# A change to a kernel

A Trainium2 kernel in raw Bass. Each change is traced through the code before it is run; then its result is given, and at the end why.

## The inputs

From the reference program:

~~~python
kernel_name = 'mk_prb_d2_jaxref_r4_de5c35'
~~~

The reference program's inputs, by name, type and shape:

~~~text
L0_attn_x: float32 [8, 512, 256]
L0_attn_Wq: float32 [256, 1024]
L0_attn_Wk: float32 [256, 1024]
L0_attn_Wv: float32 [256, 1024]
L0_attn_Wproj: float32 [1024, 256]
L0_attn_q_rms_w: float32 [64]
L0_attn_k_rms_w: float32 [64]
L0_attn_omega: float32 [16]
L0_attn_u: float32 [16, 64]
L0_ffn_gate_w: float32 [32, 256]
L0_ffn_gate_b: float32 [32]
L0_ffn_w1: float32 [32, 257, 1024]
L0_ffn_w2: float32 [32, 1025, 256]
L1_attn_W_K: float32 [256, 256]
L1_attn_W_V: float32 [256, 256]
L1_attn_W1: float32 [64, 256]
L1_attn_W2: float32 [256, 64]
L1_attn_m1: float32 [64, 256]
L1_attn_m2: float32 [256, 64]
L1_ffn_router_w: float32 [16, 256]
L1_ffn_router_b: float32 [16]
L1_ffn_w1: float32 [1024, 256]
L1_ffn_b1: float32 [1024]
L1_ffn_w2: float32 [256, 1024]
L1_ffn_b2: float32 [256]
~~~

## The kernel

This version passes the check below. Parts that the changes do not touch are left out, as marked.

~~~python
import math
from collections import namedtuple
from contextlib import ExitStack
import concourse.bass as bass
import concourse.mybir as mybir
F32 = mybir.dt.float32
F32R = mybir.dt.float32r
U32 = mybir.dt.uint32
ALU = mybir.AluOpType
ACT = mybir.ActivationFunctionType
AX = mybir.AxisListType
P = 128
# ... lines 13 to 15 left out
class Signal:
    def __init__(self, ctx, nc, name, per, unit=1):
        self.per, self.unit = per, unit
        self.sem = ctx.enter_context(nc.semaphore(name))
    def at(self, turn, n=None):
        n = self.per if n is None else n
        return max(turn * (self.per * self.unit) + n * self.unit, 0)
# ... lines 23 to 25 left out
        self.sem = ctx.enter_context(nc.semaphore(name))
# ... lines 27 to 30 left out
def share(nc, ctx, name, *sets):
# ... lines 32 to 36 left out
    ctx.enter_context(nc.sbuf_tensor(name, [P, most], F32))
# ... lines 38 to 41 left out
def build(nc, t, out):
    x_in = t["L0_attn_x"]
    B, T, C = x_in.shape
    NT = T // P
    KC = C // P
    H, D = t["L0_attn_u"].shape
    HP = H // 2
    E = t["L0_ffn_gate_w"].shape[0]
    F = t["L0_ffn_w1"].shape[2]
# ... lines 51 to 55 left out
    GRP = P // E
# ... lines 57 to 63 left out
    with ExitStack() as whole:
        def sb_in(ctx):
            return lambda name, shape, dt=F32: ctx.enter_context(nc.sbuf_tensor(name, shape, dt))
        def banks(ctx, n, name):
            return [ctx.enter_context(nc.psum_tensor(f"{name}{i}", [P, 512], F32)) for i in range(n)]
        sb = sb_in(whole)
        ident = sb("ident", [P, P])
# ... lines 71 to 73 left out
        with ExitStack() as ctx, nc.Block() as block:
            s_zero = ctx.enter_context(nc.semaphore("s_zero"))
            @block.gpsimd
            def _(eng):
                eng.memset(ident[:, :], 0.0).then_inc(s_zero, 1)
                eng.memset(half[:, :], -0.5)
                eng.wait_ge(s_zero, 1)
                eng.affine_select(out=ident[:, :], in_=ident[:, :], compare_op=ALU.not_equal, fill=1.0,
                                  base=0, pattern=[[-1, P]], channel_multiplier=1)
        g = dict(nc=nc, B=B, T=T, C=C, NT=NT, KC=KC, H=H, D=D, HP=HP, E=E, F=F, NB=NB, HC=HC, M1=M1, TOPK=TOPK, GRP=GRP,
                 sb_in=sb_in, banks=banks, ident=ident, merged=merged, half=half, carrier=carrier,
# ... lines 85 to 90 left out
def attention_constants(g, ctx):
    KC, HP, NT, T, C, H, D = (g[k] for k in ("KC", "HP", "NT", "T", "C", "H", "D"))
# ... lines 93 to 105 left out
    return dict(
# ... lines 107 to 114 left out
        qaug=sb("qaug", [P, T], F32R),
# ... lines 116 to 133 left out
def route_tokens(nc, t, g):
    B, T, C, NT, KC, E, H, D = (g[k] for k in ("B", "T", "C", "NT", "KC", "E", "H", "D"))
    ident, merged, half = g["ident"], g["merged"], g["half"]
# ... lines 137 to 139 left out
    c_hi, c_lo, qaug, kaug, ag, tok, bias2 = (g[k] for k in ("c_hi", "c_lo", "qaug", "kaug", "ag", "tok", "bias2"))
    slopes = alibi_slopes(H)
    SLOTS = 3
    with ExitStack() as ctx:
# ... lines 144 to 179 left out
        bT, bL, bP, bM = (rt[0:2], rt[2:4]), rt[4], rt[5], rt[6]
# ... lines 181 to 200 left out
        with nc.Block() as block:
            @block.sync
            def _(eng):
                def get(b):
                    eng.dma_start(x[b % SLOTS][:, :, :], t["L0_attn_x"][b].rearrange("(n p) c -> p n c", p=P)).then_inc(load[b % SLOTS].sem, 16)
                get(0)
                eng.dma_start(gate_in[:, :], t["L0_ffn_gate_w"]).then_inc(gate_load.sem, 16)
                eng.dma_start(gate_b[:, :], t["L0_ffn_gate_b"].unsqueeze(1)).then_inc(gate_load.sem, 16)
                get(1)
                get(2)
# ... lines 211 to 218 left out
                for b in range(B):
                    put(b)
                    if b + 3 < B:
                        eng.wait_ge(xn_done.sem, xn_done.at(b))
                        get(b + 3)
# ... lines 224 to 230 left out
            def _(eng):
                eng.wait_ge(gate_load.sem, gate_load.at(0))
                for k in range(KC):
                    m = eng.transpose(bP[:, k * E:(k + 1) * E], gate_in[:, k * P:(k + 1) * P], ident[0:E, 0:E])
                m.then_inc(gate_t.sem, 1)
                def turn_x(b):
                    eng.wait_ge(lo_done.sem, lo_done.at(b - 2))
                    eng.wait_ge(xn_done.sem, xn_done.at(b))
                    for k in range(KC):
                        for n in range(NT):
                            m = eng.transpose(bT[b % 2][k][:, n * P:(n + 1) * P], xn[b % SLOTS][:, n, k * P:(k + 1) * P], ident[:, :])
                        m.then_inc(pe_xT.sem, 1)
                def gate(b):
# ... lines 244 to 247 left out
                    for k in range(KC):
                        eng.wait_ge(lo_done.sem, lo_done.at(b, k + 1))
                        for w, a in ((gT_hi, x_lo), (gT_lo, x_hi), (gT_hi, x_hi)):
                            m = eng.matmul(bL[0:E, :], w[:, k, :], a[:, k, :], start=start,
                                           stop=(k == KC - 1 and w is gT_hi and a is x_hi))
                            start = False
                    m.then_inc(pe_gate.sem, 1)
                def turn_pick(b):
                    eng.wait_ge(pick_done.sem, pick_done.at(b))
                    eng.wait_ge(pickT_done.sem, pickT_done.at(b - 1))
                    for n in range(NT):
                        m = eng.transpose(bP[:, n * E:(n + 1) * E], pick[:, b % 2, n * P:(n + 1) * P], ident[0:E, 0:E])
# ... lines 260 to 279 left out
            def _(eng):
# ... lines 281 to 286 left out
                for rows in (slice(0, D), slice(D, P)):
                    for i, name in enumerate(("L0_attn_q_rms_w", "L0_attn_k_rms_w")):
                        eng.dma_start(qk_w[rows, i:i + 1], t[name].unsqueeze(1)).then_inc(qk_load.sem, 16)
# ... lines 290 to 299 left out
                def split_high(b):
# ... lines 301 to 304 left out
                    for k in range(KC):
                        eng.wait_ge(pe_xT.sem, pe_xT.at(b, k + 1))
                        eng.activation(x_hi[:, k, :], bT[b % 2][k][:, :], ACT.Copy).then_inc(hi_done.sem, 1)
# ... lines 308 to 318 left out
                def copy_pick(b):
                    eng.wait_ge(pe_merged.sem, pe_merged.at(b - 1))
                    eng.wait_ge(pe_pickT.sem, pe_pickT.at(b))
                    eng.activation(pickT[:, :, :], bP[:, 0:NT * E].rearrange("p (n e) -> p n e", n=NT), ACT.Copy).then_inc(pickT_done.sem, 1)
                def copy_merged(b):
                    eng.wait_ge(pe_merged.sem, pe_merged.at(b))
                    eng.activation(merged[:, :, :, b],
                                   bM[:, 0:KC * E].rearrange("p (k e) -> p k e", k=KC), ACT.Copy).then_inc(merged_done.sem, 1)
                def split_weights(i, k):
                    eng.wait_ge(w_load.sem, w_load.at(0))
                    eng.activation(w_hi[:, k, :, i * P:(i + 1) * P],
                                   raw_w[:, k, i, :].rearrange("p (h n) -> p h n", n=P), ACT.Copy).then_inc(w_hi_done.sem, 1)
# ... lines 331 to 353 left out
            def _(eng):
# ... lines 355 to 379 left out
                for i, h in enumerate(range(0, P, D)):
                    rows = qaug32[h:h + D, :]
                    eng.wait_ge(aug_set.sem, aug_set.at(0, 1 + 2 * i))
                    eng.affine_select(out=rows, in_=rows, compare_op=ALU.is_ge, fill=1.0, base=1, pattern=[[0, T]],
                                      channel_multiplier=-1).then_inc(aug_set.sem, 1)
                    eng.wait_ge(aug_set.sem, aug_set.at(0, 2 + 2 * i))
                    eng.affine_select(out=rows, in_=rows, compare_op=ALU.is_ge, fill=0.0, base=3, pattern=[[0, T]],
# ... lines 387 to 399 left out
            def _(eng):
# ... lines 401 to 464 left out
                def finish_omega():
# ... lines 466 to 474 left out
                    eng.tensor_copy(qaug[:, :], qaug32[:, :])
                moments(0)
                eng.wait_ge(gate_t.sem, gate_t.at(0))
                grid = bP[:, 0:KC * E].rearrange("p (k e) -> p k e", k=KC)
# ... lines 479 to 500 left out
def attend(nc, t, out, g):
    B, T, C, NT, KC, H, D, HP, E, F, GRP = (g[k] for k in (
        "B", "T", "C", "NT", "KC", "H", "D", "HP", "E", "F", "GRP"))
    merged, eo_d = g["merged"], g["eo_d"]
    FW = F // GRP
    NF = FW // P
    NTURN = B * HP
# ... lines 508 to 510 left out
    ident = g["ident"]
# ... lines 512 to 514 left out
    xT_hi, xT_lo, qaug, kaug, ag, tok, bias2 = (g[k] for k in ("c_hi", "c_lo", "qaug", "kaug", "ag", "tok", "bias2"))
    off = [P * c * (c + 1) // 2 for c in range(NT + 1)]
# ... lines 517 to 519 left out
    with ExitStack() as ctx:
# ... lines 521 to 533 left out
        qT = sb("qT", [P, T])
        kT = sb("kT", [P, T])
        scores, hidden = share(
            nc, ctx, "area_p",
            tuple((f"prob{u}{h}", [P, off[NT]], F32) for u in range(2) for h in range(2)) + (
                ("probT0", [P, off[NT]], F32), ("probT1", [P, off[NT]], F32), ("v", [P, 3, NT, P], F32)),
            (("hT_hi", [P, HC, T], F32R), ("hT_lo", [P, HC, T], F32R), ("mem", [M1 + 1, T], F32)))
        prob = [[scores[f"prob{u}{h}"] for h in range(2)] for u in range(2)]
        probT = [scores[f"probT{h}"] for h in range(2)]
        v = scores["v"]
# ... lines 544 to 546 left out
        area_y = sb("area_y", [P, HP * T])
        yT = area_y[:, :].rearrange("p (h n) -> p h n", h=HP)
# ... lines 549 to 552 left out
        area_w1 = sb("area_w1", [P, KC * F])
        w1 = area_w1[:, :].rearrange("p (k f) -> p k f", k=KC)
        bias1 = sb("bias1", [P, FW])
        area_w2 = sb("area_w2", [P, GRP * NF * C])
        w2 = area_w2[:, :].rearrange("p (j c) -> p j c", j=GRP * NF)
        hid = sb("hid", [P, 2, FW])
        hidT = sb("hidT", [P, NF, P])
# ... lines 560 to 571 stand in the diff
        w1_load, w2_load, eo_store = ev("w1_load", 1, 16), ev("w2_load", 1, 16), ev("eo_store", 1, 16)
        bias1_load, bias2_load, biased = ev("bias1_load", GRP, 16), ev("bias2_load", 1, 16), ev("biased", 1)
        pe_q, pe_t, pe_s, pe_y, pe_o = ev("pe_q", NT), ev("pe_t", 3), ev("pe_s", 8), ev("pe_y", 1), ev("pe_o", 4)
        pe_p0, pe_p1 = ev("pe_p0", 3), ev("pe_p1", 3)
        pe_h, pe_hT, pe_eo = ev("pe_h", 1), ev("pe_hT", 1), ev("pe_eo", 1)
        raw_A, squared, r0_done, gate_exp = ev("raw_A", NT - 1), ev("squared", 1), ev("r0_done", 2), ev("gate_exp", 2)
        kT_done, kaug_done, exp_done = ev("kT_done", 1), ev("kaug_done", 1), ev("p_exp", 8)
        pt0_A, pt1_A, y_done, hid_done = ev("pt0_A", 2), ev("pt1_A", 2), ev("y_done", 1), ev("hid_done", 1)
        raw_D, ssd, newton, norm_done = ev("raw_D", 1), ev("ssd", 2), ev("newton", 3), ev("norm_done", 1)
        gate_in, gate_g, qT_done, maxed = ev("gate_in", 2), ev("gate_g", 1), ev("qT_done", 1), ev("maxed", 8)
        rec_done, p_done, pt0_D, pt1_D = ev("rec_done", 2), ev("p_done", 2), ev("pt0_D", 1), ev("pt1_D", 1)
        o_done, hidT_done, eo_done = ev("o_done", 4), ev("hidT_done", 1), ev("eo_done", 1)
# ... lines 584 to 586 left out
        prep_hi, prep_done, spread_set, prepared = ev("prep_hi", 1), ev("prep_done", 1), ev("spread_set", 4), ev("prepared", 1)
        def begins_in(s):
            return 2 * (s // 4) + s % 4 if s < NTURN and s % 4 < 2 else None
        def ends_in(s):
            return 2 * (s // 4) + s % 4 - 2 if s < NTURN and s % 4 >= 2 else None
# ... lines 592 to 607 left out
        def filled(n):
            dst, width, srcs = jobs[n]
            rows, cols = dst[0].shape[0], width * len(srcs or (0,) * KC)
            view = bQ[n % 2][0:rows, 0:cols]
            return view.rearrange("p (a b) -> p a b", b=dst[0].shape[2]) if len(dst[0].shape) == 3 else view
        jobs_at = {(NTURN - 2, 0): (0, 1), (NTURN - 2, 1): (2, 3), (NTURN - 2, 2): (4,), (NTURN - 2, 3): (5,),
                   (NTURN - 1, 0): (6,), (NTURN - 1, 1): (7,), (NTURN - 1, 2): (8,), (NTURN - 1, 3): (9,),
                   (NTURN, 0): (10,), (NTURN, 1): (11,)}
        second = second_layer(nc, t, out, dict(
            g, ctx=ctx, up_hi=up_hi, up_lo=up_lo, downT_hi=downT_hi, downT_lo=downT_lo, readT_hi=readT_hi, readT_lo=readT_lo,
            spread=spread, shutT=shutT, rT=rT, number=number, area_raw=area_raw, area_sq=area_sq, hidden=hidden,
            area_y=area_y, area_w1=area_w1, area_w2=area_w2, bF=bS[0:2], bR=bS[2], bU=bQ, bD=bR[0:2], bMem=bR[2],
            x1_stored=xr_store, prepared=prepared))
        with nc.Block() as block:
            @block.sync
            def _(eng):
                def load_xT(b):
                    eng.wait_ge(pe_q.sem, pe_q.at((b - 1) * HP - 1))
                    eng.dma_start(xT_hi[:, b % 2, :, :].bitcast(F32), xnT_hi_d[b]).then_inc(xT_load[b % 2].sem, 16)
                    eng.dma_start(xT_lo[:, b % 2, :, :].bitcast(F32), xnT_lo_d[b]).then_inc(xT_load[b % 2].sem, 16)
                def load_w1(m):
# ... lines 629 to 631 left out
                    for j in range(GRP):
                        eng.dma_start(bias1[j * E:(j + 1) * E, :], t["L0_ffn_w1"][m, C, j * FW:(j + 1) * FW].partition_broadcast(E)).then_inc(
                            bias1_load.sem, 16)
                def load_w2(m):
                    eng.wait_ge(pe_eo.sem, pe_eo.at(m - 1))
                    eng.dma_start(w2[:, :, :], t["L0_ffn_w2"][m, 0:F, :].rearrange("(j p) c -> p j c", p=P)).then_inc(w2_load.sem, 16)
                    eng.wait_ge(eo_done.sem, eo_done.at(m - 1))
                    eng.dma_start(bias2[0:E, :], t["L0_ffn_w2"][m, F, :].partition_broadcast(E)).then_inc(bias2_load.sem, 16)
                def store_eo(m):
                    eng.wait_ge(eo_done.sem, eo_done.at(m))
# ... lines 642 to 657 left out
                for s in range(NTURN + 1):
                    b = s // HP
                    if begins_in(s) is not None and begins_in(s) + 1 < E:
# ... lines 661 to 672 left out
                    if ends_in(s) is not None:
                        store_eo(ends_in(s))
                        if ends_in(s) + 1 < E:
                            load_w2(ends_in(s) + 1)
# ... lines 677 to 688 left out
            def _(eng):
                def project(j, n):
                    if n == 0:
                        eng.wait_ge(xT_load[(j // HP) % 2].sem, xT_load[(j // HP) % 2].at(j // HP // 2 - 1))
                        eng.wait_ge(raw_A.sem, raw_A.at(j - 1, 2))
                    elif n == 1:
                        eng.wait_ge(raw_A.sem, raw_A.at(j - 1, 3))
                    elif n == 2:
                        eng.wait_ge(raw_D.sem, raw_D.at(j))
                    else:
                        eng.wait_ge(raw_A.sem, raw_A.at(j, 1))
                    start = True
                    for k in range(KC):
                        for a, w in ((xT_lo, w_hi), (xT_hi, w_lo), (xT_hi, w_hi)):
                            m = eng.matmul(bQ[n % 2][:, 0:W], a[:, (j // HP) % 2, k, n * P:(n + 1) * P], w[:, k, j % HP, :],
                                           start=start, stop=(k == KC - 1 and a is xT_hi and w is w_hi))
                            start = False
                    m.then_inc(pe_q.sem, 1)
                def scores(c):
# ... lines 708 to 738 stand in the diff
                        m = eng.transpose(bR[0][:, n * P:(n + 1) * P], qkn[:, n, 0:P], ident[:, :])
                    m.then_inc(pe_t.sem, 1)
                def turn_k(j):
                    for n in range(NT):
                        m = eng.transpose(bR[1][:, n * P:(n + 1) * P], qkn[:, n, P:2 * P], ident[:, :])
# ... lines 744 to 750 stand in the diff
                def turn_p(s, h, i):
                    chunks, pe_p = ((0,), (1,), (2, 3))[i], (pe_p0, pe_p1)[h]
# ... lines 753 to 776 stand in the diff
                        for h in range(2):
                            m = eng.matmul(bY[h * D:(h + 1) * D, kc * P:T], v[:, s % 3, kc, h * D:(h + 1) * D],
# ... lines 779 to 785 stand in the diff
                        for j in range(GRP):
                            p = eng.matmul(bX[j * E:(j + 1) * E, 0:FW], tok[:, k, :], w1[:, k, j * FW:(j + 1) * FW],
# ... lines 788 to 800 stand in the diff
                        for j in range(GRP):
                            p = eng.matmul(bX[j * E:(j + 1) * E, 0:C], hidT[:, f, j * E:(j + 1) * E],
                                           w2[:, j * NF + f, :], start=(f == 0), stop=(f == NF - 1))
                    p.then_inc(pe_eo.sem, 1)
                def output(b, n):
                    if n == 0:
                        eng.wait_ge(y_done.sem, y_done.at(b * HP + HP - 1))
# ... lines 808 to 811 left out
                    else:
                        eng.wait_ge(prep_done.sem, prep_done.at(len(jobs) - 1))
                    for h in range(HP):
                        m = eng.matmul(bQ[n % 2][:, 0:C], yT[:, h, n * P:(n + 1) * P], w_proj[:, h, :],
                                       start=(h == 0), stop=(h == HP - 1))
                    m.then_inc(pe_o.sem, 1)
                def prepare(s, slot):
                    for n in jobs_at.get((s, slot), ()):
                        dst, width, srcs = jobs[n]
                        if n == 0:
                            eng.wait_ge(g["l1_load"], 9 * 16)
                            eng.wait_ge(raw_A.sem, raw_A.at(NTURN - 1))
                        eng.wait_ge(prep_done.sem, prep_done.at(n - 2))
                        if srcs is None:
                            for k in range(KC):
                                for kk in range(KC):
                                    m = eng.matmul(bQ[n % 2][:, k * M1:(k + 1) * M1], wk[:, kk, k * P:(k + 1) * P],
                                                   m1T[:, kk, :], start=(kk == 0), stop=(kk == KC - 1))
                        else:
                            for i, src in enumerate(srcs):
                                rows, cols = src.shape
                                m = eng.transpose(bQ[n % 2][0:cols, i * width:(i + 1) * width], src, ident[0:rows, 0:rows])
                        m.then_inc(pe_prep.sem, 1)
                for j in range(2):
                    for n in range(NT):
                        project(j, n)
                turn_q(0)
                turn_k(0)
                turn_aug(0)
                for s in range(NTURN + 1):
                    if s < NTURN:
# ... lines 843 to 878 stand in the diff
                    if s + 2 < NTURN:
                        project(s + 2, 3)
                    prepare(s, 3)
                    if 0 < s < NTURN and s % HP == 0:
                        for n in range(NT):
                            output(s // HP - 1, n)
                second.tensor(eng, lambda n: output(B - 1, n))
            @block.scalar
            def _(eng):
                eng.preload_act_table_set("natural_log_exp_and_others")
                def take_raw(j, n):
                    eng.wait_ge(pe_q.sem, pe_q.at(j, n + 1))
                    if n == 1:
                        eng.wait_ge(v_done.sem, v_done.at(j - 2))
                        eng.wait_ge(norm_done.sem, norm_done.at(j - 2))
                        eng.wait_ge(gate_in.sem, gate_in.at(j - 2))
                    eng.activation(raw[:, j % 2, n, :], bQ[n % 2][:, 0:W], ACT.Copy).then_inc(raw_A.sem, 1)
                def square(j):
                    eng.wait_ge(raw_A.sem, raw_A.at(j))
                    eng.wait_ge(raw_D.sem, raw_D.at(j))
                    eng.wait_ge(ssd.sem, ssd.at(j - 1, 1))
                    eng.activation(sq[:, :, :], raw[:, j % 2, :, 0:2 * P], ACT.Square).then_inc(squared.sem, 1)
                def rsqrt(j):
                    eng.wait_ge(ssd.sem, ssd.at(j))
                    eng.activation(lnv[:, :], ss[:, :], ACT.Ln).then_inc(r0_done.sem, 1)
                    eng.wait_ge(newton.sem, newton.at(j - 1))
                    eng.wait_ge(r0_done.sem, r0_done.at(j, 1))
                    eng.activation(r0[:, :], lnv[:, :], ACT.Exp, scale=-0.5).then_inc(r0_done.sem, 1)
# ... lines 907 to 912 left out
                def copy_k(j):
                    eng.wait_ge(pe_s.sem, pe_s.at(j - 1))
                    eng.wait_ge(pe_t.sem, pe_t.at(j, 2))
                    eng.activation(kT[:, :], bR[1][:, :], ACT.Copy).then_inc(kT_done.sem, 1)
                def copy_aug(j):
                    eng.wait_ge(pe_t.sem, pe_t.at(j, 3))
                    eng.activation(kaug[0:AG, :], bR[2][0:AG, :], ACT.Copy).then_inc(kaug_done.sem, 1)
                def exps(s, c):
                    if c == NT - 1:
                        eng.wait_ge(rec_done.sem, rec_done.at(s - 1))
                    for h in range(2):
                        i = order.index((c, h))
                        eng.wait_ge(maxed.sem, maxed.at(s, i + 1))
                        sl = prob[s % 2][h][:, off[c]:off[c + 1]]
                        eng.activation(sl, sl, ACT.Exp, scale=-1.0, bias=low[:, i:i + 1],
                                       accum_out=den[:, i:i + 1]).then_inc(exp_done.sem, 1)
                def copy_p(s, h, i):
                    pe_p, done = (pe_p0, pe_p1)[h], (pt0_A, pt1_A)[h]
                    if h == 0 and i == 0:
# ... lines 932 to 938 stand in the diff
                    eng.activation(yT[:, s % HP, :], bY[:, :], ACT.Copy).then_inc(y_done.sem, 1)
                def gelu(pair):
                    eng.wait_ge(biased.sem, biased.at(2 * pair + 1))
                    eng.activation(hid[:, :, :], hid[:, :, :], ACT.Gelu).then_inc(hid_done.sem, 1)
                    eng.preload_act_table_set("natural_log_exp_and_others")
                def prepare(s, slot):
                    for n in jobs_at.get((s, slot), ()):
                        if n in wide:
                            eng.wait_ge(pe_prep.sem, pe_prep.at(n))
                            eng.activation(jobs[n][0][0], filled(n), ACT.Copy).then_inc(prep_hi.sem, 1)
                for j in range(2):
                    for n in range(1, NT):
                        take_raw(j, n)
                    if j == 0:
                        square(0)
                        rsqrt(0)
                        gate(0)
                copy_k(0)
                copy_aug(0)
# ... lines 958 to 992 stand in the diff
                    if s + 2 < NTURN:
                        take_raw(s + 2, 3)
                    prepare(s, 3)
                second.scalar(eng)
            @block.vector
            def _(eng):
                def take_raw(j):
                    eng.wait_ge(pe_q.sem, pe_q.at(j, 1))
                    eng.wait_ge(v_done.sem, v_done.at(j - 2))
                    eng.wait_ge(squared.sem, squared.at(j - 2))
                    eng.tensor_copy(raw[:, j % 2, 0, :], bQ[0][:, 0:W]).then_inc(raw_D.sem, 1)
                def mean_square(j):
                    eng.wait_ge(squared.sem, squared.at(j))
                    eng.tensor_reduce(ss[:, :], sq[:, :, :].rearrange("p n (i d) -> p (n i) d", d=D), AX.X,
                                      ALU.add).then_inc(ssd.sem, 1)
                    eng.wait_ge(ssd.sem, ssd.at(j, 1))
                    eng.tensor_scalar(ss[:, :], ss[:, :], 1.0 / D, EPS, ALU.mult, ALU.add).then_inc(ssd.sem, 1)
                def newton_step(j):
                    eng.wait_ge(r0_done.sem, r0_done.at(j))
                    eng.scalar_tensor_tensor(nw[:, :], r0[:, :], -0.5, r0[:, :], ALU.mult, ALU.mult).then_inc(newton.sem, 1)
                    eng.wait_ge(newton.sem, newton.at(j, 1))
                    eng.tensor_tensor(nw[:, :], nw[:, :], ss[:, :], ALU.mult).then_inc(newton.sem, 1)
                    eng.wait_ge(newton.sem, newton.at(j, 2))
                    eng.scalar_tensor_tensor(rs[:, :, :].rearrange("p n i -> p (n i)"), nw[:, :], 1.5,
                                             r0[:, :], ALU.add, ALU.mult).then_inc(newton.sem, 1)
# ... lines 1018 to 1034 left out
                def copy_q(j):
                    eng.wait_ge(pe_s.sem, pe_s.at(j - 1))
                    eng.wait_ge(pe_t.sem, pe_t.at(j, 1))
                    eng.tensor_scalar(qT[:, :], bR[0][:, :], q_scale[:, 0:1], None, ALU.mult).then_inc(qT_done.sem, 1)
                def lows(s, c):
                    if c == NT - 1:
                        eng.wait_ge(pe_p1.sem, pe_p1.at(s - 2))
                        eng.wait_ge(exp_done.sem, exp_done.at(s - 1))
                    for h in range(2):
                        i, at = place[c, h]
# ... lines 1045 to 1051 stand in the diff
                    eng.wait_ge(exp_done.sem, exp_done.at(s, 4 * half + 4))
                    eng.reciprocal(rec[:, 4 * half:4 * half + 4], den[:, 4 * half:4 * half + 4]).then_inc(rec_done.sem, 1)
                    eng.wait_ge(rec_done.sem, rec_done.at(s, half + 1))
                    for h in range(2):
                        for c in ((3, 1), (2, 0))[half]:
                            k = order.index((c, h))
                            sl = prob[s % 2][h][:, off[c]:off[c + 1]]
                            p = eng.tensor_scalar(sl, sl, rec[:, k:k + 1], None, ALU.mult)
                        if half == 1:
                            p.then_inc(p_done.sem, 1)
                def copy_p(s, h):
                    pe_p, done = (pe_p0, pe_p1)[h], (pt0_D, pt1_D)[h]
                    if h == 0:
# ... lines 1065 to 1071 stand in the diff
                    eng.wait_ge(pe_hT.sem, pe_hT.at(m - 2))
                    eng.tensor_tensor(hid[:, m % 2, :], bX[:, 0:FW], bias1[:, :], ALU.add).then_inc(biased.sem, 1)
# ... lines 1074 to 1080 stand in the diff
                    eng.wait_ge(bias2_load.sem, bias2_load.at(m))
                    eng.tensor_tensor(eo[:, :], bX[:, 0:C], bias2[:, :], ALU.add).then_inc(eo_done.sem, 1)
                def output(b, n):
                    eng.wait_ge(xr_load.sem, xr_load.at(b))
                    eng.wait_ge(pe_o.sem, pe_o.at(b, n + 1))
                    eng.tensor_tensor(xr[:, n, :], bQ[n % 2][:, 0:C], xr[:, n, :], ALU.add).then_inc(o_done.sem, 1)
                def prepare(s, slot):
                    for n in jobs_at.get((s, slot), ()):
                        dst = jobs[n][0]
                        eng.wait_ge(pe_prep.sem, pe_prep.at(n))
                        if n in wide:
                            eng.wait_ge(prep_hi.sem, prep_hi.at(wide.index(n)))
                            eng.tensor_tensor(dst[1], filled(n), dst[0].bitcast(F32), ALU.subtract).then_inc(prep_done.sem, 1)
                        else:
                            eng.tensor_copy(dst[0], filled(n)).then_inc(prep_done.sem, 1)
                    if (s, slot) == (NTURN, 1):
                        eng.wait_ge(prep_done.sem, prep_done.at(len(jobs) - 1))
                        for part in (readT_hi, readT_lo):
                            eng.tensor_scalar(part[:, :, M1:P], up_lo[:, :, 0, M1:P].bitcast(F32), 0.0, None, ALU.mult)
                        eng.wait_ge(spread_set.sem, spread_set.at(0))
                        eng.tensor_copy(spread[:, :, :], sp[:, :, :]).then_inc(prepared.sem, 1)
                take_raw(0)
                mean_square(0)
                newton_step(0)
                gate_input(0)
                norm(0)
                gate(0)
                take_raw(1)
                copy_q(0)
# ... lines 1110 to 1136 stand in the diff
                        add_bias(begins_in(s))
                    prepare(s, 2)
                    if s + 1 < NTURN:
                        copy_q(s + 1)
                    if s < NTURN:
                        divide(s, 1)
                    if ends_in(s) is not None:
                        copy_expert_output(ends_in(s))
                    prepare(s, 3)
# ... lines 1146 to 1150 left out
            def _(eng):
# ... lines 1152 to 1169 left out
                def take_v(j):
                    eng.wait_ge(raw_A.sem, raw_A.at(j))
                    eng.wait_ge(raw_D.sem, raw_D.at(j))
# ... lines 1173 to 1179 left out
                for s in range(NTURN):
                    if begins_in(s) is not None:
# ... lines 1182 to 1198 left out
def second_layer(nc, t, out, g):
    B, T, C, NT, KC, E, NB, HC, M1, TOPK, GRP, F = (g[k] for k in (
        "B", "T", "C", "NT", "KC", "E", "NB", "HC", "M1", "TOPK", "GRP", "F"))
    ident, half, pick_d, x1_d, eo_d, ctx = (g[k] for k in ("ident", "half", "pick_d", "x1_d", "eo_d", "ctx"))
# ... lines 1203 to 1206 left out
    bF, bR, bU, bD, bMem = (g[k] for k in ("bF", "bR", "bU", "bD", "bMem"))
# ... lines 1208 to 1214 left out
    area = g["area_w1"]
    x1 = area[:, :].rearrange("p (u n c) -> p u n c", u=2, n=NT)
    area = g["area_w2"]
    xn = area[:, 0:N].rearrange("p (n c) -> p n c", n=NT)
    xT = area[:, N:2 * N].rearrange("p (k n) -> p k n", k=KC)
    hT = g["area_y"][:, :].rearrange("p (h n) -> p h n", h=HC)
    hT_hi, hT_lo, mem = (g["hidden"][k] for k in ("hT_hi", "hT_lo", "mem"))
    area = g["area_sq"]
    at = 0
# ... lines 1224 to 1238 left out
    pe_add, pe_xT, pe_r, pe_shut = ev("pe_add", 2), ev("pe_xT3", 2), ev("pe_r", 1), ev("pe_shut", 1)
# ... lines 1240 to 1271 left out
    def tensor(eng, output):
        def add(b):
# ... lines 1274 to 1276 left out
            for n in range(NT):
                m = eng.matmul(bF[n // 2][:, (n % 2) * C:(n % 2 + 1) * C], pick4[:, n * P:(n + 1) * P], eo[:, :],
# ... lines 1279 to 1281 left out
        def turn_x(b):
            eng.wait_ge(xn_done.sem, xn_done.at(b))
            eng.wait_ge(x1_done.sem, x1_done.at(b))
            for k in range(KC):
                for n in range(NT):
                    m = eng.transpose(bF[k][:, n * P:(n + 1) * P], xn[:, n, k * P:(k + 1) * P], ident[:, :])
                m.then_inc(pe_xT.sem, pe_xT.unit)
        def router(b):
            eng.wait_ge(xT_done.sem, xT_done.at(b))
            eng.wait_ge(logit_done.sem, logit_done.at(b - 1))
            for n in range(NT):
                for k in range(KC):
                    m = eng.matmul(bR[:, n * NB:(n + 1) * NB], xT[:, k, n * P:(n + 1) * P], rT[:, k, :],
                                   start=(k == 0), stop=(k == KC - 1))
            m.then_inc(pe_r.sem, pe_r.unit)
        def turn_shut(b):
            eng.wait_ge(shut_done.sem, shut_done.at(b))
            for n in range(NT):
                m = eng.transpose(bF[0][0:NB, n * P:(n + 1) * P], shut[:, n, :], ident[:, :])
            m.then_inc(pe_shut.sem, pe_shut.unit)
        def product(b, bank, hi, lo, first, done):
            start = first
            for k in range(KC):
                for w, x in ((lo, xT_hi), (hi, xT_lo), (hi, xT_hi)):
                    m = eng.matmul(bank[:, :], w[:, k, :], x[:, b % 2, k, :], start=start,
                                   stop=(k == KC - 1 and w is hi and x is xT_hi))
                    start = False
            m.then_inc(done.sem, done.unit)
        def memory(b):
# ... lines 1311 to 1313 left out
            product(b, bMem, readT_hi, readT_lo, True, pe_mem)
        def up(b, hs):
            for h in hs:
# ... lines 1317 to 1322 left out
                eng.matmul(bU[h % 2][:, :], spread[:, h, :], shutT[:, b % 2, :], start=True, stop=False)
                product(b, bU[h % 2], up_hi[:, :, h, :], up_lo[:, :, h, :], False, pe_up)
        def down(b, ns):
            for n in ns:
# ... lines 1327 to 1331 left out
                o = bD[n // 2][:, (n % 2) * C:(n % 2 + 1) * C]
                eng.matmul(o, mem[:, n * P:(n + 1) * P], backT[:, :], start=True, stop=False)
                for h in range(HC):
# ... lines 1335 to 1337 left out
                    for part, w in ((hT_lo, downT_hi), (hT_hi, downT_lo), (hT_hi, downT_hi)):
                        m = eng.matmul(o, part[:, h, n * P:(n + 1) * P], w[:, h, :], start=False,
                                       stop=(h == HC - 1 and part is hT_hi and w is downT_hi))
# ... lines 1341 to 1371 left out
    def scalar(eng):
        def copy_x(b):
# ... lines 1374 to 1376 left out
            for k in range(KC):
                eng.wait_ge(pe_xT.sem, pe_xT.at(b, k + 1))
                eng.activation(xT[:, k, :], bF[k][:, :], ACT.Copy).then_inc(xT_done.sem, xT_done.unit)
        def memory(b):
            eng.wait_ge(pe_mem.sem, pe_mem.at(b))
            eng.wait_ge(pe_down.sem, pe_down.at(b - 1))
            eng.activation(mem[0:M1, :], bMem[0:M1, :], ACT.Gelu).then_inc(mem_done.sem, mem_done.unit)
        def relu(b, hs):
            for h in hs:
                eng.wait_ge(pe_up.sem, pe_up.at(b, h + 1))
                eng.wait_ge(relu_lo_done.sem, relu_lo_done.at(b - 1, h + 1))
                eng.activation(hT[:, h, :], bU[h % 2][:, :], ACT.Relu, bias=b1[:, h:h + 1]).then_inc(relu32_done.sem, relu32_done.unit)
                eng.activation(hT_hi[:, h, :], bU[h % 2][:, :], ACT.Relu, bias=b1[:, h:h + 1]).then_inc(relu_done.sem, relu_done.unit)
# ... lines 1390 to 1408 left out
    def vector(eng, output):
        def norm(b):
            eng.wait_ge(load.sem, load.at(b))
            eng.wait_ge(out_done.sem, out_done.at(b - 2))
            for i in range(2):
                eng.wait_ge(pe_add.sem, pe_add.at(b, i + 1))
                eng.tensor_tensor(
                    x1[:, b % 2, 2 * i:2 * i + 2, :], bF[i][:, :].rearrange("p (n c) -> p n c", n=2),
# ... lines 1417 to 1437 left out
        def choose(b):
            eng.wait_ge(pe_r.sem, pe_r.at(b))
            eng.tensor_tensor(
                logit[:, :, :], bR[:, 0:NT * NB].rearrange("p (n i) -> p n i", n=NT),
# ... lines 1442 to 1460 left out
        def copy_shut(b):
            eng.wait_ge(pe_shut.sem, pe_shut.at(b))
            eng.wait_ge(pe_up.sem, pe_up.at(b - 2))
            eng.tensor_copy(shutT[:, b % 2, :], bF[0][0:NB, :]).then_inc(shutT_done.sem, shutT_done.unit)
# ... lines 1465 to 1472 left out
        def finish(b):
            eng.wait_ge(store.sem, store.at(b - 1))
            for i in range(2):
                eng.wait_ge(pe_down.sem, pe_down.at(b, i + 1))
                eng.tensor_tensor(
                    xo[:, 2 * i:2 * i + 2, :], bD[i][:, :].rearrange("p (n c) -> p n c", n=2),
# ... lines 1479 to 1521 left out
~~~

## The check

Each version is built for the chip and then run in the instruction-level simulator with its race detector on. The run must end, and the outputs must be finite and agree with the reference within bounds. A version can fail by a data race, a semaphore race, a deadlock, NaN or inf, wrong values, a read of memory that it has not written, or a refusal by the build. The simulator fills memory that was never written with NaN and refuses most reads of bytes that still belong to an earlier tile.

## Change 1, to the kernel above

~~~diff
--- before.py
+++ after.py
@@ -560,12 +560,12 @@
         eo = sb("eo", [P, C])
         bank = g["banks"](ctx, 8, "at")
         bQ, bR, bS = bank[0:2], bank[2:5], bank[5:8]
-        bY = bR[2]
-        bX = bS[2]
-        bS = bS + [bQ[0]]
+        bY, bX, bH = bS
+        bP = (bS, [bR[2], bR[0], bR[1]])
+        bC = bS + [bR[2], bR[0], bR[1]]
         order = [(c, h) for c in (3, 1, 2, 0) for h in range(2)]
         place = {(3, 0): (0, 0), (3, 1): (1, 0), (1, 0): (2, 0), (1, 1): (3, 0),
-                 (2, 0): (1, 0), (2, 1): (0, 0), (0, 0): (1, 3 * P), (0, 1): (0, 3 * P)}
+                 (2, 0): (4, 0), (2, 1): (5, 0), (0, 0): (4, 3 * P), (0, 1): (5, 3 * P)}
         ev = lambda name, per, unit=1: Signal(ctx, nc, name, per, unit)
         xr_load, xr_store = ev("xr_load", 1, 16), ev("xr_store", 1, 16)
         xT_load = [ev(f"xT_load{u}", 2, 16) for u in range(2)]
@@ -708,31 +708,24 @@
                     for h in range(2):
                         i, at = place[c, h]
                         rows = slice(h * D, (h + 1) * D)
-                        eng.matmul(bS[i][:, at:at + (c + 1) * P], qT[rows, c * P:(c + 1) * P], kT[rows, 0:(c + 1) * P],
+                        eng.matmul(bC[i][:, at:at + (c + 1) * P], qT[rows, c * P:(c + 1) * P], kT[rows, 0:(c + 1) * P],
                                    start=True, stop=False)
                     for h in range(2):
                         i, at = place[c, h]
                         rows = slice(h * D, (h + 1) * D)
-                        m = eng.matmul(bS[i][:, at:at + (c + 1) * P], qaug[rows, c * P:(c + 1) * P],
+                        m = eng.matmul(bC[i][:, at:at + (c + 1) * P], qaug[rows, c * P:(c + 1) * P],
                                        kaug[rows, 0:(c + 1) * P], start=False, stop=True)
                         m.then_inc(pe_s.sem, 1)
-                def scores_3(s):
+                def all_scores(s):
                     eng.wait_ge(maxed.sem, maxed.at(s - 1))
-                    scores(3)
-                def scores_210(s):
+                    eng.wait_ge(y_done.sem, y_done.at(s - 2))
                     if begins_in(s - 1) is not None:
                         eng.wait_ge(biased.sem, biased.at(begins_in(s - 1)))
                     if s > 1 and ends_in(s - 1) is not None:
                         eng.wait_ge(eo_done.sem, eo_done.at(ends_in(s - 1)))
-                    eng.wait_ge(raw_D.sem, raw_D.at(s + 2 if s + 2 < NTURN else NTURN - 1))
-                    for n in jobs_at.get((s, 1), ()):
-                        eng.wait_ge(prep_done.sem, prep_done.at(n))
-                    scores(1)
-                    eng.wait_ge(maxed.sem, maxed.at(s, 2))
-                    if ends_in(s) is not None:
-                        eng.wait_ge(hidT_done.sem, hidT_done.at(ends_in(s)))
-                    scores(2)
-                    scores(0)
+                        eng.wait_ge(hidT_done.sem, hidT_done.at(ends_in(s - 1)))
+                    for c in (3, 1, 2, 0):
+                        scores(c)
                 def turn_q(j):
                     eng.wait_ge(norm_done.sem, norm_done.at(j))
                     for n in range(NT):
@@ -744,7 +737,6 @@
                     m.then_inc(pe_t.sem, 1)
                 def turn_aug(j):
                     eng.wait_ge(aug_done.sem, aug_done.at(j))
-                    eng.wait_ge(y_done.sem, y_done.at(j - 2))
                     for n in range(NT):
                         m = eng.transpose(bR[2][0:AG, n * P:(n + 1) * P], ag[:, n, :].bitcast(F32), ident[:, :])
                     m.then_inc(pe_t.sem, 1)
@@ -753,24 +745,26 @@
                     at = 0
                     for kc in chunks:
                         for c in range(kc, NT):
-                            m = eng.transpose(bR[i][:, at:at + P],
+                            m = eng.transpose(bP[h][i][:, at:at + P],
                                               prob[s % 2][h][:, off[c] + kc * P:off[c] + (kc + 1) * P], ident[:, :])
                             at += P
                     m.then_inc(pe_p.sem, 1)
                 def turn_p0(s):
                     eng.wait_ge(p_done.sem, p_done.at(s, 1))
                     for i in range(3):
+                        if s + 1 < NTURN:
+                            eng.wait_ge(maxed.sem, maxed.at(s + 1, i + 1))
                         turn_p(s, 0, i)
                 def turn_p1(s):
                     eng.wait_ge(p_done.sem, p_done.at(s, 2))
-                    eng.wait_ge(pt0_A.sem, pt0_A.at(s, 1))
-                    turn_p(s, 1, 0)
-                    eng.wait_ge(pt0_D.sem, pt0_D.at(s))
-                    turn_p(s, 1, 1)
-                    eng.wait_ge(pt0_A.sem, pt0_A.at(s, 2))
-                    turn_p(s, 1, 2)
+                    for i in range(3):
+                        if s + 1 < NTURN:
+                            eng.wait_ge(maxed.sem, maxed.at(s + 1, (4, 7, 8)[i]))
+                        turn_p(s, 1, i)
                 def values(s):
                     eng.wait_ge(v_done.sem, v_done.at(s))
+                    eng.wait_ge(pt0_A.sem, pt0_A.at(s))
+                    eng.wait_ge(pt0_D.sem, pt0_D.at(s))
                     eng.wait_ge(pt1_D.sem, pt1_D.at(s))
                     eng.wait_ge(pt1_A.sem, pt1_A.at(s))
                     for kc in range(NT):
@@ -779,7 +773,8 @@
                                            probT[h][:, offT[kc]:offT[kc + 1]], start=(kc == 0), stop=(kc == NT - 1))
                     m.then_inc(pe_y.sem, 1)
                 def hidden(m, s):
-                    eng.wait_ge(maxed.sem, maxed.at(s, 4))
+                    eng.wait_ge(maxed.sem, maxed.at(s, 2))
+                    eng.wait_ge(pt0_D.sem, pt0_D.at(s - 1))
                     eng.wait_ge(tok_done.sem, tok_done.at(m))
                     eng.wait_ge(w1_load.sem, w1_load.at(m))
                     for k in range(KC):
@@ -788,13 +783,13 @@
                                            start=(k == 0), stop=(k == KC - 1))
                     p.then_inc(pe_h.sem, 1)
                 def turn_hidden(m, s):
-                    eng.wait_ge(maxed.sem, maxed.at(s, 1))
+                    eng.wait_ge(pt0_A.sem, pt0_A.at(s - 1))
                     eng.wait_ge(hid_done.sem, hid_done.at(m // 2))
                     for f in range(NF):
-                        p = eng.transpose(bS[0][:, f * P:(f + 1) * P], hid[:, m % 2, f * P:(f + 1) * P], ident[:, :])
+                        p = eng.transpose(bH[:, f * P:(f + 1) * P], hid[:, m % 2, f * P:(f + 1) * P], ident[:, :])
                     p.then_inc(pe_hT.sem, 1)
                 def expert_output(m, s):
-                    eng.wait_ge(maxed.sem, maxed.at(s, 4))
+                    eng.wait_ge(pt0_D.sem, pt0_D.at(s - 1))
                     eng.wait_ge(hidT_done.sem, hidT_done.at(m))
                     eng.wait_ge(w2_load.sem, w2_load.at(m))
                     for f in range(NF):
@@ -843,36 +838,35 @@
                         eng.wait_ge(qT_done.sem, qT_done.at(s))
                         eng.wait_ge(kT_done.sem, kT_done.at(s))
                         eng.wait_ge(kaug_done.sem, kaug_done.at(s))
-                        scores_3(s)
+                        all_scores(s)
                     else:
                         eng.wait_ge(y_done.sem, y_done.at(s - 2))
+                        eng.wait_ge(eo_done.sem, eo_done.at(E - 1))
                     if s > 0:
                         turn_p0(s - 1)
                     if s + 2 < NTURN:
                         eng.wait_ge(o_done.sem, o_done.at((s - 1) // HP - 1))
                         project(s + 2, 0)
                     prepare(s, 0)
+                    if s + 2 < NTURN:
+                        project(s + 2, 1)
+                    prepare(s, 1)
                     if s > 0:
                         turn_p1(s - 1)
                     if ends_in(s) is not None:
                         turn_hidden(ends_in(s), s)
                     if s + 2 < NTURN:
-                        project(s + 2, 1)
-                    prepare(s, 1)
-                    if s < NTURN:
-                        scores_210(s)
+                        project(s + 2, 2)
+                    prepare(s, 2)
                     if s > 0:
                         values(s - 1)
                     if begins_in(s) is not None:
                         hidden(begins_in(s), s)
                     if ends_in(s) is not None:
                         expert_output(ends_in(s), s)
-                    if s < NTURN:
-                        eng.wait_ge(maxed.sem, maxed.at(s, 4))
-                    if s + 2 < NTURN:
-                        project(s + 2, 2)
-                    prepare(s, 2)
                     if s + 1 < NTURN:
+                        if s == 0:
+                            eng.wait_ge(maxed.sem, maxed.at(0, 8))
                         turn_q(s + 1)
                         turn_k(s + 1)
                         turn_aug(s + 1)
@@ -932,7 +926,7 @@
                         eng.wait_ge(pe_y.sem, pe_y.at(s - 1))
                     eng.wait_ge(pe_p.sem, pe_p.at(s, i + 1))
                     x, y = segT[i]
-                    eng.activation(probT[h][:, x:y], bR[i][:, 0:y - x], ACT.Copy).then_inc(done.sem, 1)
+                    eng.activation(probT[h][:, x:y], bP[h][i][:, 0:y - x], ACT.Copy).then_inc(done.sem, 1)
                 def copy_y(s):
                     eng.wait_ge(pe_o.sem, pe_o.at(s // HP - 1))
                     eng.wait_ge(pe_y.sem, pe_y.at(s))
@@ -958,35 +952,37 @@
                 for s in range(NTURN + 1):
                     if s + 1 < NTURN:
                         square(s + 1)
-                    if s > 0:
-                        copy_p(s - 1, 0, 0)
-                        copy_p(s - 1, 0, 2)
                     if s % 4 == 2:
                         gelu(s // 4)
                     elif s < NTURN:
                         exps(s, 3)
+                        exps(s, 1)
+                    if s > 0:
+                        copy_p(s - 1, 0, 0)
+                        copy_p(s - 1, 0, 2)
                     prepare(s, 0)
+                    if s + 1 < NTURN:
+                        rsqrt(s + 1)
+                    if s + 2 < NTURN:
+                        take_raw(s + 2, 1)
+                    prepare(s, 1)
                     if s > 0:
                         copy_p(s - 1, 1, 0)
                         copy_p(s - 1, 1, 2)
-                    if s + 1 < NTURN:
-                        rsqrt(s + 1)
                     if s % 4 == 2:
                         exps(s, 3)
-                    prepare(s, 1)
-                    if s + 2 < NTURN:
-                        take_raw(s + 2, 1)
+                        exps(s, 1)
+                    if s < NTURN:
+                        exps(s, 2)
                     if s + 1 < NTURN:
                         gate(s + 1)
+                    if s + 2 < NTURN:
+                        take_raw(s + 2, 2)
+                    prepare(s, 2)
                     if s < NTURN:
-                        exps(s, 1)
-                        exps(s, 2)
                         exps(s, 0)
                     if s > 0:
                         copy_y(s - 1)
-                    prepare(s, 2)
-                    if s + 2 < NTURN:
-                        take_raw(s + 2, 2)
                     if s + 1 < NTURN:
                         copy_k(s + 1)
                         copy_aug(s + 1)
@@ -1045,7 +1041,7 @@
                         k = order.index((c, h))
                         eng.wait_ge(pe_s.sem, pe_s.at(s, {3: k + 1, 1: k + 1, 2: 8, 0: 8}[c]))
                         eng.tensor_tensor_reduce(
-                            out=prob[s % 2][h][:, off[c]:off[c + 1]], in0=bS[i][:, at:at + (c + 1) * P],
+                            out=prob[s % 2][h][:, off[c]:off[c + 1]], in0=bC[i][:, at:at + (c + 1) * P],
                             in1=mask[:, (NT - 1 - c) * P:T], scale=-1.0, scalar=-LOWEST, op0=ALU.add, op1=ALU.min,
                             accum_out=low[:, k:k + 1]).then_inc(maxed.sem, 1)
                 def divide(s, half):
@@ -1065,7 +1061,7 @@
                         eng.wait_ge(pe_y.sem, pe_y.at(s - 1))
                     eng.wait_ge(pe_p.sem, pe_p.at(s, 2))
                     x, y = segT[1]
-                    eng.tensor_copy(probT[h][:, x:y], bR[1][:, 0:y - x]).then_inc(done.sem, 1)
+                    eng.tensor_copy(probT[h][:, x:y], bP[h][1][:, 0:y - x]).then_inc(done.sem, 1)
                 def add_bias(m):
                     eng.wait_ge(bias1_load.sem, bias1_load.at(m))
                     eng.wait_ge(pe_h.sem, pe_h.at(m))
@@ -1074,7 +1070,7 @@
                 def copy_hidden(m):
                     eng.wait_ge(pe_hT.sem, pe_hT.at(m))
                     eng.wait_ge(pe_eo.sem, pe_eo.at(m - 1))
-                    eng.tensor_copy(hidT[:, :, :], bS[0][:, 0:FW].rearrange("p (f q) -> p f q", f=NF)).then_inc(hidT_done.sem, 1)
+                    eng.tensor_copy(hidT[:, :, :], bH[:, 0:FW].rearrange("p (f q) -> p f q", f=NF)).then_inc(hidT_done.sem, 1)
                 def copy_expert_output(m):
                     eng.wait_ge(pe_eo.sem, pe_eo.at(m))
                     eng.wait_ge(eo_store.sem, eo_store.at(m - 1))
@@ -1110,27 +1106,28 @@
                 for s in range(NTURN + 1):
                     if s < NTURN:
                         lows(s, 3)
+                        lows(s, 1)
+                    if s + 1 < NTURN:
+                        mean_square(s + 1)
+                    if s < NTURN:
+                        lows(s, 2)
+                        lows(s, 0)
+                    if s + 2 < NTURN:
+                        take_raw(s + 2)
+                    prepare(s, 0)
                     if s > 0:
                         copy_p(s - 1, 0)
-                    if s + 2 < NTURN:
-                        take_raw(s + 2)
+                    prepare(s, 1)
                     if s + 1 < NTURN:
-                        mean_square(s + 1)
-                    prepare(s, 0)
+                        newton_step(s + 1)
                     if s > 0:
                         copy_p(s - 1, 1)
-                    if ends_in(s) is not None:
-                        copy_hidden(ends_in(s))
                     if s + 1 < NTURN:
-                        newton_step(s + 1)
                         gate_input(s + 1)
                         norm(s + 1)
                         gate(s + 1)
-                    prepare(s, 1)
-                    if s < NTURN:
-                        lows(s, 1)
-                        lows(s, 2)
-                        lows(s, 0)
+                    if ends_in(s) is not None:
+                        copy_hidden(ends_in(s))
                     if s < NTURN:
                         divide(s, 0)
                     if begins_in(s) is not None:
~~~

### Trace

1. The diff, hunk by hunk.
- Allocation: bY, bX, bH become banks 5, 6, 7. bP is (5,6,7) for h=0 and (4,2,3) for h=1. bC is 5,6,7,4,2,3. `place` moves chunks 2 and 0 to bC[4] and bC[5].
- PE scores: one `all_scores` replaces the two halves. The y_done wait leaves `turn_aug`.
- PE `turn_p0`/`turn_p1`: new banks, with waits on maxed.
- PE values, hidden, turn_hidden, expert_output: new pt0 waits.
- PE loop: projects and prepares move. There is a last-turn eo_done wait and a maxed(0,8) wait.
- ScalarE and VectorE: reads follow bP, bC and bH, and both loops are reordered.

2. Score placement. (3,0), (3,1), (1,0), (1,1) go to banks 5, 6, 7, 4. (2,0) and (0,0) share bank 2 at columns 0..383 and 384..511. (2,1) and (0,1) share bank 3. Does the start of chunk 0 clear an open group? Chunk 2 has already issued its stop in that bank, and PE runs matmuls in order, so only closed groups lose bits. h=0 and h=1 use different row tiles, and they never share a bank here. Reads of chunks 2 and 0 wait for pe_s 8, so no read meets a write in banks 2 or 3.

3. Who used these banks before `all_scores(s)`? Bank 5 held y of s-2, and `y_done.at(s-2)` = s-1 closes it. Bank 6 held hidden or expert output, closed by biased or eo_done. Bank 7 held the hidden transpose, closed by hidT_done. Banks 2, 3, 4 held q, k and aug transposes, closed by qT_done, kT_done and kaug_done. The probability copies of s-2 were awaited by `values(s-2)` earlier on the PE queue. At s=0 the guard `s > 1` avoids ends_in(-1), which would give -1.

4. `turn_p0(s-1)` at iteration s. It waits for maxed(s,1), (s,2), (s,3). The increment order is (3,0), (3,1), (1,0), (1,1), (2,0), (2,1), (0,0), (0,1). Bank 5 is free at 1, bank 6 at 2, bank 7 at 3. `turn_p1` uses 4, 7, 8: bank 4 is free at 4, bank 2 after (0,0) at 7, bank 3 after (0,1) at 8. For s=1 the thresholds are 9, 10, 11 and then 12, 15, 16, as `Signal.at` gives.

5. Last trip, s=NTURN, has no scores. `y_done.at(s-2)` frees bank 5 from the y copy of the turn before. `eo_done.at(E - 1)` frees bank 6. Bank 7's reader was awaited by the last expert_output through hidT_done. Banks 4, 2, 3 were cleared by maxed 8 and the pt1 waits one turn before.

6. Later users inside iteration s. `values` writes bank 5 after all pt0 and pt1 waits. `hidden` writes bank 6 after maxed(s,2) and `pt0_D.at(s-1)`, which is 0 at s=0. `turn_hidden` writes bank 7 after both pt0_A copies. `expert_output` repeats the bank 6 wait. `turn_q(s+1)` writes bank 2: for s>0, `turn_p1` has waited for maxed 8 and `values` for pt1; for s=0 the new maxed(0,8) stands alone and is enough. y no longer lives in bank 4, so the wait removed from `turn_aug` protected nothing that remains.

7. bQ. The dropped maxed wait before `project(s + 2, 2)` guarded scores in bQ[0], which no longer go there. `project` keeps raw_A(j-1,2), raw_A(j-1,3), raw_D(j), raw_A(j,1) for n=0..3. Prepare jobs keep `prep_done.at(n - 2)`. The bank alternation therefore remains guarded.

8. Is there a cycle in a middle turn? VectorE starts with all lows(s), which need only scores(s) and finished work of s-1; mean_square(s+1) needs square(s+1), first on ScalarE. PE then passes turn_p0, project 0 and project 1. VectorE takes raw 0 and copies p0. ScalarE does exps 3 and 1, p0 copies, rsqrt and raw 1. Raw 1 needs norm_done(s), from the previous turn. Then turn_p1, the p1 copies, gate(s+1) and project 2 follow. ScalarE's exps(s,2) precedes its gate but needs only maxed, already issued. divide(s,0) needs exp_done 4. No edge points back.

9. The case s%4==2: gelu goes first and needs biased of the previous turn. exps 3 and 1 come after the p1 copies but still before exps 2 and 0, so exp_done counts keep their meaning. turn_hidden waits for this gelu, which does not wait for it.

10. Prepare slots. At NTURN-2, PE jobs 0 and 1 follow turn_p0. In slot 0 of the later turns ScalarE copies the wide parts after its p0 copies, and VectorE subtracts before its own p0 copy. Job 2 waits for prep_done 1, which VectorE reaches without job 2. VectorE's slot 1 precedes newton_step; ScalarE has already run rsqrt by then. In slot 2, PE waits only for earlier prep_done values. The slots form no cycle.

11. SBUF reuse under earlier lows and exps. prob[s%2] is guarded by pe_p1.at(s-2), low by exp_done.at(s-1), and den by rec_done.at(s-1), all at c=3, which stays first. probT copies retain pe_y.at(s-2). hid and hidT retain their pe_hT and pe_eo waits.

12. Hand-over to the second layer: bF is banks 5 and 6, its bR is bank 7. Bank 6 and 7 readers of the last p0 are awaited by `values`. Bank 5 now holds the last y, read by ScalarE's `copy_y`. `output(B-1,0)` waits for that y_done. Whether `add(0)` comes before `output`, and what it waits for, stands in left-out lines (1274 to 1276 and 1341 to 1371). If add came first without such a wait, it would be a PSUM race; the printed lines do not establish it.

13. Weighing: the printed bank changes each have a matching wait, and no queue cycle appears. The riskiest new access is PE writing banks 5 to 7 and 4, 2, 3 with probability transposes while VectorE still reads scores. `maxed.at(s + 1, i + 1)` and `(4, 7, 8)[i]` close it. The residual risk is bank 5 at the hand-over, a race if it fails. The forecast is a pass.

Verdict before the run: it passes the check (chance of passing: 62 in 100).

### Result

The version failed with a data race.

~~~text
PsumBankConflict: PSUM bank conflict (core 0): Activation READ(at5) and the earlier PE WRITE(at5) both use PSUM bank 5, partitions 0-31, and nothing orders them: the earlier instruction is PE instruction #6174 and engine Activation is only synchronized with PE instructions through #6172.
Prior Instruction I-9722 :  PE Matmult out=[dt.float32@at5_set+256:[[512, 128], [1, 256]]] in=[dt.float32@area_raw_set+2560:[[3088, 128], [1, 256]], dt.float32@area_raw_set+2176:[[3088, 128], [1, 128]]] start_tensor_calc=True stop_tensor_calc=True tile_size=(128, 128) tile_position=(0, 0)  update:S[pe_add]++1
Current Instruction I-15272 : ACT Activation wait:S[pe_y]>=64 out=[dt.float32@area_y_set+3584:[[4096, 128], [1, 512]]] in=[dt.float32@at5_set:[[512, 128], [1, 512]], 0, 1, 0] func=ActivationFunctionType.Copy  update:S[y_done]++1
~~~

## Trying a fix

Step 12 named it. Bank `at5` is `bF[0]` and, since the change, `bY`: the `pe_add` matmul overtakes the last `copy_y`, the Activation waiting for `pe_y` 64. The tensor queue needs `y_done` 64 before `second.tensor`; a wait there also keeps the bank plan.

~~~diff
--- before.py
+++ after.py
@@ -877,4 +877,5 @@
                         for n in range(NT):
                             output(s // HP - 1, n)
+                eng.wait_ge(y_done.sem, y_done.at(NTURN - 1))
                 second.tensor(eng, lambda n: output(B - 1, n))
             @block.scalar
~~~

`y_done.at(NTURN - 1)` is 64, reached only when the last `copy_y` has finished reading bank 5. That copy needs `values(NTURN - 1)` and the output of the batch before, both already issued on the tensor queue, so no cycle arises. The readers of banks 6, 7, 2, 3 and 4 are awaited by `values`. What remains is a fault in the second layer's left-out lines that this stop hid, which seems unlikely. Chance of passing: 90 in 100.

The patched version passed the check.

The run confirms that the wait before `second.tensor` orders the bank 5 write after the last `copy_y`, and that no cycle or hidden fault follows; the patched version was not run on a chip. It cures the fault and keeps the new bank plan. It gives up any overlap of the second layer's first tensor work with that copy. `add` could hold the wait instead, if `y_done` were passed in.

## Why change 1 failed

One bank and quadrant must not be written by TensorE while ScalarE reads it, and queue order on TensorE does not hold ScalarE back. Before the change y stood in `bR[2]`, bank 4, apart from `bF=bS[0:2]`, so the first write to `bF` needed no wait for `copy_y`.

The Trainium skill's page on PSUM says that such an overlap raises `PSUM_COLLISION` and mostly gives wrong read data. A matmul that simply comes first destroys y.

The trace in hindsight. Step 12 found the exact place, bank 5 at the hand-over with `copy_y` as its reader, then left it open, and step 13 forecast a pass.

It was assumed that `add(0)` might follow `output` or carry a wait. The printed code weighs against such a wait. The dictionary given to `second_layer` names `x1_stored` and `prepared` but not `y_done`, and `second.tensor(eng, lambda n: output(B - 1, n))` leaves the place of the output to the second layer, so the printed lines do not settle the order. The run of the failing version shows that the write comes without the wait.

Step 5 checked only the y of turn 62, through `y_done.at(s - 2)`, which is 63 at s=64. The y of turn 63 needs 64, the count that the patched version waits for. Step 13's claim that the printed bank changes each have a matching wait is therefore false: the move of y into `bF[0]` has none.

Step 8 also misorders VectorE's queue: `mean_square(s + 1)` stands between `lows(s, 1)` and `lows(s, 2)`, so the last two lows do depend on `square(s + 1)`. That is harmless, because `square(s + 1)` comes first on ScalarE. The thresholds of step 4 hold.

To carry over. When a change gives an accumulator another PSUM bank, follow its last value into any later phase that receives banks by alias, and check that the phase's first write to that bank is ordered after that value's last reader, by a wait of its own or by one that already stands before it.
